# A change to a kernel

A Trainium2 kernel in raw Bass. Each change is traced through the code before it is run; then its result is given, and at the end why.

## The inputs

The reference program's inputs, by name, type and shape:

~~~text
x: float32 [2048, 64]
adj: int32 [2048, 2048]
L0_gnn_W: float32 [64, 64]
L0_gnn_a: float32 [128, 1]
L1_gnn_W: float32 [64, 64]
L1_gnn_a: float32 [128, 1]
L2_gnn_W: float32 [2, 64, 64]
L2_gnn_lin_w: float32 [2, 128, 32]
L2_gnn_lin_b: float32 [2, 32]
L2_gnn_attn: float32 [2, 32, 1]
L2_gnn_mlp_w: float32 [192, 64]
L2_gnn_mlp_b: float32 [64]
L3_gnn_w_k: float32 [64, 8]
L3_gnn_w_q: float32 [64, 8]
~~~

## The kernel

This version passes the check below. Parts that the changes do not touch are left out, as marked.

~~~python
import math
from contextlib import ExitStack
import concourse.bass as bass
from concourse import mybir
P = 128
N = 2048
F = 64
NB = N // P
CH = 1024
NCH = N // CH
CB = CH // P
HB = CB // 2
BANK = 512
U = 4
GAT = 4
# ... lines 16 to 18 left out
WIN = 32
# ... lines 20 to 22 left out
SPAN = WIN * EXPS * 128 * (1 - 2.0 ** -12)
SLOPE = 0.2
FIX = GAT
REACH = 8.1
LEAN = 5.5 * 128
PARTS = 3
KR = PARTS * PARTS * EMB
# ... lines 30 to 32 left out
for _name, _width in (("ident", P), ("center", P), ("pick", 2), ("wt", GAT * 2 * (F + 2)),
                      ("half", 2), ("win", WIN), ("wTt", GAT * P), ("av", GAT * 2), ("lwT", 2 * P), ("atv", 2),
# ... lines 35 to 41 left out
def program(nc, xT_d, cst_d, late_d, adjT_d, out_d):
# ... lines 43 to 46 left out
    with ctx:
        def sb(name, shape, dt=f32):
            return ctx.enter_context(nc.sbuf_tensor(name, shape, dt))
        def ps(name, shape):
            return ctx.enter_context(nc.psum_tensor(name, shape, f32))
        def sem(name):
            return ctx.enter_context(nc.semaphore(name))
# ... lines 54 to 61 left out
        aB = sb("aB", [P, N])
        KQ = wB[:].bitcast(bf16).rearrange("p (c t n) -> p c t n", c=NCH, t=2)
        accf = aB
        row3 = sb("row3", [PARTS, CH], bf16)
# ... lines 66 to 73 left out
        ident, center, pick = const("ident"), const("center"), const("pick")
        wt = const("wt").rearrange("p (l k) -> p l k", l=GAT)
        wt4 = const("wt").rearrange("p (l h f) -> p l h f", l=GAT, h=2)
        half = const("half")
        mw = const("mw").rearrange("p (t f) -> p t f", t=3)
        wkq, mb, win = const("wkq"), const("mb"), const("win")
        restore = const("restore")
        wTt = const("wTt")[0:F].rearrange("p (l k) -> p l k", l=GAT)
        av = const("av")[0:F].rearrange("p (l t) -> p l t", l=GAT)
        lwT = const("lwT")[0:32].rearrange("p (l k) -> p l k", l=2)
        atv, lbv = const("atv")[0:32], const("lbv")[0:32]
# ... lines 85 to 90 stand in the diff
        mhalf = sb("mhalf", [P, CB])
        lnS = sb("lnS", [P, 1])
        cb = sb("cb", [P, 2])
        x = sb("x", [P, NCH, BANK])
        xq = sb("xq", [P, NCH, BANK])
        hq = sb("hq", [P, NCH, BANK])
        g = sb("g", [P, NCH, BANK])
        h0 = sb("h0", [P, NCH, BANK])
        h1 = sb("h1", [P, NCH, BANK])
        sS = sb("sS", [P, BANK])
        pS = big[:, 5 * N:5 * N + CH].bitcast(f32)
# ... lines 102 to 107 left out
        sq = sb("sq", [P, NCH, BANK])
        Wh = [sb(f"Wh{k}", [P, NB, F]) for k in range(2)]
        level = sb("level", [P, NB, WIN], bf16)
        gridz = sb("gridz", [P, NB, WIN])
        code = gridz[:].rearrange("p b w -> p (b w)")
        uv = [sb(f"uv{k}", [P, NB, 2]) for k in range(2)]
        v8 = [sb(f"v8{k}", [P, NB]) for k in range(2)]
        v2 = [sb(f"v2{k}", [P, NB]) for k in range(2)]
        vext = sb("vext", [P, 2])
        rowx = sb("rowx", [2, 1])
        diag2 = sb("diag2", [2, 2])
        rng = sb("rng", [P, 4])
        wsq = sb("wsq", [F, FIX])
        normsq = sb("normsq", [P, FIX])
        norm = sb("norm", [P, FIX])
        bound = sb("bound", [P, FIX])
        step = sb("step", [P, FIX])
# ... lines 125 to 130 stand in the diff
        rr = sb("rr", [P, NB])
        ff = sb("ff", [P, NB])
        ffk = sb("ffk", [P, NB])
        wS = sb("wS", [P, CB])
        r1 = sb("r1", [P, CB])
        r2 = sb("r2", [P, CB])
        w3 = sb("w3", [P, NB, PARTS], bf16)
        kq = sb("kq", [P, CB, 2, EMB])
        kqr = sb("kqr", [P, CB, 2, EMB])
        parts = sb("parts", [P, CB, 2, PARTS, EMB], bf16)
        Kst = sb("Kst", [P, CB, KPAD], bf16)
# ... lines 142 to 149 left out
        X = [ps(f"X{k}", [P, CH]) for k in range(2)]
        PROD = [ps(f"PROD{k}", [P, BANK]) for k in range(2)]
        S = ps("S", [P, BANK])
        M = ps("M", [P, BANK])
# ... lines 154 to 163 left out
        consts = sem("consts")
# ... lines 165 to 181 left out
        wrow_ready = sem("wrow_ready")
        wB_psum = sem("wB_psum")
        wB_ready = sem("wB_ready")
# ... lines 185 to 190 left out
        level_ready = sem("level_ready")
        nv_param = sem("nv_param")
        wsquare_ready = sem("wsquare_ready")
        reachsq_ready = sem("reachsq_ready")
        reach_ready = sem("reach_ready")
        wsq_ready = sem("wsq_ready")
        norm_psum = sem("norm_psum")
        normsq_ready = sem("normsq_ready")
        norm_ready = sem("norm_ready")
        top_psum = sem("top_psum")
# ... lines 201 to 206 stand in the diff
        p_free = sem("p_free")
        p_added = sem("p_added")
        prod_done = sem("prod_done")
        s_copied = sem("s_copied")
        p_copied = sem("p_copied")
        sum_psum = sem("sum_psum")
        rec_ready = sem("rec_ready")
        rec_psum = sem("rec_psum")
        om_ready = sem("om_ready")
        t_ready = sem("t_ready")
# ... lines 217 to 244 left out
        q_psum = sem("q_psum")
        z_ready = sem("z_ready")
        zT_psum = sem("zT_psum")
        y_ready = sem("y_ready")
        out_ready = sem("out_ready")
        TURN = [(PROD[0], PROD[1]), (M, PROD[1])]
        LOWER = [(M, S), (M, PROD[1])]
        LAG = 5
        back = [X[0][:, BANK:CH], M[:]]
        ADD_BEHIND = ({3: (1,), 6: (4,), 8: (5,), 12: (10,)}, {3: (1,), 5: (2, 3), 7: (4,)})
# ... lines 255 to 261 stand in the diff
            return ((0, 1, 4, 5, 10), (0, 1, 2, 3, 4))[c_all % NCH]
        def first_sum(c_all):
            return next(k for k in range(1, NB, 2) if k not in added(c_all))
        def added_by(c_all, k):
            return ADDS * (c_all - 1) + max(added(c_all).index(k), 1)
        def kept(c, k):
            return att[c][:, (k + CB) % NB if c == 0 else k, :]
        def blocks(c, hh):
            return slice(CB * c + HB * hh, CB * c + HB * (hh + 1))
# ... lines 271 to 279 stand in the diff
            return (X[1][:, 0:BANK] if n % 2 == 0 else M, EB[n % 2])[hh]
        def slot(n):
            return stage[:, SLOT_OF[n], :] if SLOT_OF[n] < 8 else aB[:, CH:N].bitcast(i32)
        def uses(n):
            return sum(1 for m in range(n + 1) if SLOT_OF[m] == SLOT_OF[n])
        def by_dve(n):
            return n < NB and n % 3 == 0
        def copies_by_dve(n):
            return sum(1 for m in range(n + 1) if by_dve(m))
        def copies_by_act(n):
# ... lines 290 to 294 left out
        def feat(hh):
            return slice(F * hh, F * (hh + 1))
        def cols(c):
            return slice(c * CH, (c + 1) * CH)
        def half_cols(c, hh):
            return slice(c * CH + hh * BANK, c * CH + (hh + 1) * BANK)
# ... lines 301 to 308 left out
                        sp.wait_ge(adj8_dve, copies_by_dve(held[-1]))
                b = n % NB
                sp.dma_start(slot(n), adjT_d[b * P:(b + 1) * P, cols(n // NB)]).then_inc(ld_adj[SLOT_OF[n]], 16)
            sp.dma_start(late[:], late_d).then_inc(ld_late, 16)
            for c in range(NCH):
                sp.wait_ge(out_ready, c + 1)
                sp.dma_start(out_d[c], x[:, c, :]).then_inc(st_out, 16)
            sp.wait_ge(st_out, 16 * NCH)
        @block.gpsimd
        def _(pool):
# ... lines 319 to 324 stand in the diff
            pool.memset(Kst[:], 0.0).then_inc(consts, 1)
            pool.wait_ge(consts, N_C)
            n_root = [0]
            def inverse_root(dst, src):
                n_root[0] += 1
                pool.wait_ge(var_ready, n_root[0])
                pool.tensor_tensor(dst, src, mhalf[:], ALU.pow).then_inc(r_ready, 1)
            def below_one(c):
                pool.tensor_scalar(xq[:, c, :], x[:, c, :], -1.0, None, ALU.add).then_inc(xq_ready, 1)
            def mix_terms(c):
                pool.wait_ge(h0_ready, c + 1)
                pool.tensor_scalar(xq[:, c, :], h0[:, c, :], SLOPE, -(1 - SLOPE), ALU.mult, ALU.add).then_inc(xq_ready, 1)
# ... lines 337 to 341 left out
            pool.tensor_tensor(norm[:], normsq[:], mhalf[:, 0:FIX], ALU.pow).then_inc(norm_ready, 1)
# ... lines 343 to 358 left out
        def _(act):
            act.dma_start(cst[:], cst_d).then_inc(ld_c, 16)
            act.wait_ge(consts, N_C)
            def square(n):
                act.wait_ge(d_psum, n + 1)
                act.activation(sq[:, n % 2, :], centred(n)[:], ACT.Square).then_inc(sq_ready, 1)
            def w_row(n):
                act.wait_ge(wrow_psum, n + 1)
                act.activation(row3[:], EB[n % 2][:].bitcast(bf16)[0:PARTS, :], ACT.Copy).then_inc(wrow_ready, 1)
            def w_broadcast(n):
                c = n % 2
                act.wait_ge(wB_psum, n + 1)
                for hh in range(2):
                    act.activation(wB[:, half_cols(c, hh)], row_bank(n, hh)[:], ACT.Copy).then_inc(wB_ready, 1)
# ... lines 373 to 381 stand in the diff
                if t >= U:
                    act.wait_ge(p_free, (t - U) // 2 + 1)
                    if (t - U) % NB in added((t - U) // NB):
                        act.wait_ge(p_added, added_by((t - U) // NB, (t - U) % NB))
                    if (t - U) % NB >= NB - 2:
                        act.wait_ge(prod_done, (t - U) // NB + 1)
                act.activation(prob[:, t % U, :], X[t % 2][:], ACT.Exp, bias=v2[l % 2][:, k:k + 1]).then_inc(p_ready, 1)
            def sum_copy(l, c):
                act.wait_ge(p_free, (NCH * l + c + 1) * NB // 2)
                act.activation(sS[:], S[:], ACT.Copy).then_inc(s_copied, 1)
                act.wait_ge(prod_done, NCH * l + c + 1)
                act.activation(pS, PROD[c][:], ACT.Copy).then_inc(p_copied, 1)
            def elu_exp(l, c):
# ... lines 395 to 398 left out
                elif 5 <= n <= 6:
                    act.wait_ge(h_ready, n - 4)
                elif n == 7:
# ... lines 402 to 404 left out
                else:
                    ins = act.activation(eo, om, ACT.Exp, bias=lnS[:, 0:1])
# ... lines 407 to 422 left out
            def adjacency8(n):
                b, part = n % NB, cols(n // NB)
                act.wait_ge(adj_ready, n + 1)
                act.activation(adj[:, b, part], nadj[:, b, part], ACT.Identity, bias=1.0,
# ... lines 427 to 429 left out
            w_row(0)
            w_broadcast(0)
            adjacency8(4)
            adjacency8(5)
            w_row(1)
            w_broadcast(1)
            for n in range(7, NB):
                if not by_dve(n):
                    adjacency8(n)
            for l in range(GAT):
# ... lines 440 to 446 stand in the diff
                if l:
                    w_row(2 * l + 1)
                for k in range(NB):
                    exponential(l, 0, k)
                    if l == 0 and k % 2 and k < 12:
                        adjacency8(NB + 3 + k)
                        adjacency8(NB + 4 + k)
                    if l == 0 and k == 13:
# ... lines 455 to 460 stand in the diff
                    exponential(l, 1, k)
                    if k == 1:
                        sum_copy(l, 0)
                    if k == 6:
                        elu_exp(l, 0)
                    if k == 11 and l < 2:
                        square(2 * l + 2)
                    if k == 11 and l == 3:
                        square(2 * GAT - 2)
                    if k == 13 and l == 3:
# ... lines 471 to 479 left out
            def stored(c, k):
                s = NB * c + k
                act.wait_ge(s_ready, s + 1)
                act.activation(kept(c, k), X[s % 2][:], ACT.Copy).then_inc(s_stored, 1)
            def lower_row(c):
                act.wait_ge(low_psum, c + 1)
                for b in range(2):
                    act.activation(accf[:, half_cols(c, b)], LOWER[c][b][:], ACT.Copy).then_inc(low_ready, 1)
# ... lines 488 to 495 left out
            def reciprocal_copy(c):
                act.wait_ge(rowrec_psum, c + 1)
                act.activation(recB[c], (M, X[0])[c][:, 0:BANK], ACT.Copy).then_inc(recB_ready, 1)
# ... lines 499 to 505 left out
            square(2 * GAT - 1)
# ... lines 507 to 536 left out
        def _(pe):
            pe.wait_ge(consts, N_C)
# ... lines 539 to 547 left out
            for l in range(GAT):
# ... lines 549 to 552 left out
            def repeat(bank_of, count):
                for _ in range(count):
                    pe.matmul(bank_of[:, 0:BANK], bigI[:], nadj[:, 0, 0:BANK], start=True, stop=True)
            def centre(n):
# ... lines 557 to 559 left out
                elif n % 2 == 0:
# ... lines 561 to 593 left out
            def w_rows(n):
                c = n % 2
                pe.wait_ge(w3_ready, n + 1)
                for b in range(CB):
                    last = pe.transpose(EB[c][:].bitcast(bf16)[0:PARTS, b * P:(b + 1) * P], w3[:, CB * c + b, :], identb[:])
                last.then_inc(wrow_psum, 1)
            def w_broadcast(n):
                c = n % 2
                pe.wait_ge(wrow_ready, n + 1)
                for hh in range(2):
                    last = pe.matmul(row_bank(n, hh)[:], ones3[:], row3[:, hh * BANK:(hh + 1) * BANK], start=True, stop=True)
# ... lines 605 to 610 stand in the diff
                    last = pe.matmul(EB[c][feat(hh), bb * P:(bb + 1) * P], col, ident, start=True, stop=True)
                last.then_inc(rb_psum, 1)
            def reach_row():
                pe.wait_ge(vext_ready, 1)
                pe.wait_ge(p_copied, 5)
                pe.transpose(PROD[0][0:2, 0:P], vext[:], ident).then_inc(vrow_psum, 1)
            def reach_spread():
                pe.wait_ge(diag_ready, 1)
                pe.matmul(PROD[0][:, 0:2], onef2[:], diag2[:], start=True, stop=True).then_inc(range_psum, 1)
            def early_levels(l, lo, hi):
                pe.wait_ge(level_ready, 2 * l)
                pe.wait_ge(wh_ready, 2 * (2 * l + 1))
                for jb in range(lo, hi):
                    for q in range(4):
                        pe.matmul(M[WIN * q:WIN * (q + 1), :], level[:, jb, :],
                                  adj[:, jb, q * BANK:(q + 1) * BANK], start=jb == 0, stop=False)
            def top_levels(l):
                pe.wait_ge(level_ready, 2 * l + 1)
                pe.wait_ge(wB_ready, 2 * (2 * l + 1))
                for jb in range(CB if l else 0, NB):
                    if l == 0:
                        chunk_levels(0, jb)
                        continue
                    for q in range(4):
                        last = pe.matmul(M[WIN * q:WIN * (q + 1), :], level[:, jb, :],
                                         adj[:, jb, q * BANK:(q + 1) * BANK], start=jb == 0, stop=jb == NB - 1)
                if l:
                    last.then_inc(top_psum, 1)
                if l == 2:
                    root_broadcast(0)
                elif l:
                    repeat(X[0], 4)
# ... lines 643 to 649 stand in the diff
                else:
                    pe.wait_ge(adj8_act, copies_by_act(NB * c + jb))
                for q in range(2 * c, 2 * c + 2):
                    last = pe.matmul(M[WIN * q:WIN * (q + 1), :], level[:, jb, :],
# ... lines 654 to 663 stand in the diff
            def mask(l, c, k):
                t = NB * (NCH * l + c) + k
                pe.wait_ge(x_written, t + 1)
                for hh in range(2):
                    for side in range(2):
                        last = pe.matmul(X[t % 2][feat(side), hh * BANK:(hh + 1) * BANK], bigI[:, feat(side)],
                                         nadj[:, k, half_cols(c, hh)], start=False, stop=True, skip_group_check=True)
                last.then_inc(x_masked, 1)
            def products(l, c, k):
                t = NB * (NCH * l + c) + k
                pe.wait_ge(p_ready, t + 1)
                for hh in range(2):
                    last = pe.matmul(PROD[c][feat(hh), :], Wh[l % 2][:, k, :], prob[:, t % U, hh * BANK:(hh + 1) * BANK],
# ... lines 677 to 681 left out
            def sums(l, c, k):
# ... lines 683 to 690 left out
                for strip in range(4):
                    tile, hh = t - 1 + strip // 2, strip % 2
                    src = acc[c] if tile == t - 1 and k - 1 in added(c_all) else prob[:, tile % U, :]
                    last = pe.matmul(S[32 * strip:32 * strip + 32, :], onesf[:, 0:32],
                                     src[:, hh * BANK:(hh + 1) * BANK], start=k == first_sum(c_all),
# ... lines 696 to 751 left out
            pe.matmul(X[1][:, 0:FIX], onesf[0:F, 0:1].broadcast_to([F, P]), wsq[:], start=True,
                      stop=True).then_inc(norm_psum, 1)
            for n in range(NCH):
                features(n)
            for n in range(NCH):
                w_rows(n)
                w_broadcast(n)
            for l in range(GAT):
                top_levels(l)
                if l:
                    w_rows(2 * l + 1)
                repeat(M, 17 if l else 8)
# ... lines 764 to 770 stand in the diff
                    for p in range(NB // 2):
                        k = 2 * p
                        if p == 0 and l == 2:
                            pe.wait_ge(h0_ready, c + 1)
                        if c and p == NB // 2 - 1:
                            pe.wait_ge(p_ready, NB * (NCH * l + c + 1))
                            sums(l, c, k + 1)
                            products(l, c, k)
                            total(l, 1)
                            products(l, c, k + 1)
                            continue
                        if l == 0 and c == 0:
                            products(0, 0, k)
                            products(0, 0, k + 1)
                            if p == 6:
                                shift_products(0, 2, 4)
# ... lines 787 to 793 left out
                                mask(0, 1, 0)
                                mask(0, 1, 1)
                            continue
                        for i in range(2):
                            products(l, c, k + i)
                            if p < NB // 2 - 1:
                                mask(l, c, k + 2 + i)
                            else:
                                mask(l, 1, i)
                        sums(l, c, k + 1)
# ... lines 804 to 810 stand in the diff
                            total(l, 0)
                        if p == 1:
                            reciprocal_rows(l, 0)
                        if l < 2:
                            if p == 4:
                                centre(2 * l + 2)
                            if p == 5:
                                variances(2 * l + 2)
                        if l < 3:
                            if p == 2 and l == 2:
# ... lines 821 to 837 left out
                if l == 3:
                    repeat(X[0], 2)
# ... lines 840 to 842 left out
                if l < 2:
# ... lines 844 to 851 left out
                    repeat(X[0], 2)
                if l == 2:
# ... lines 854 to 857 left out
                    repeat(X[0], 4)
            def score(s):
# ... lines 860 to 862 left out
                for hh in range(2):
                    pe.matmul(X[s % 2][:, hh * BANK:(hh + 1) * BANK], bigI[:], nadj[:, jb, half_cols(c, hh)],
                              start=True, stop=False)
                for hh in range(2):
                    last = pe.matmul(X[s % 2][:, hh * BANK:(hh + 1) * BANK],
                                     KQ[0:KPAD, jb // CB, 1, (jb % CB) * P:(jb % CB + 1) * P],
                                     KQ[0:KPAD, c, 0, hh * BANK:(hh + 1) * BANK], start=False, stop=True)
# ... lines 870 to 882 left out
            def propagate(out, c, src, jb):
                for hh in range(2):
                    last = pe.matmul(out[feat(hh), :], src[:, jb, :], kept(c, jb)[:, hh * BANK:(hh + 1) * BANK],
# ... lines 886 to 892 left out
            def row_totals(c):
                pe.wait_ge(rowsum_ready, c + 1)
                for bb in range(HB):
                    last = pe.matmul((M, X[0])[c][:, 2 * bb:2 * bb + 2], sT[:, bb * P:(bb + 1) * P],
                                     ident[:, F - 1::F], start=True, stop=True)
                last.then_inc(rowsum_psum, 1)
            def spread_totals(c):
                pe.wait_ge(rowrec_ready, c + 1)
                for b in range(CB):
                    hh, bb = b % 2, b // 2
                    col = rec8[:, b:b + 1].broadcast_to([P, F])
                    last = pe.matmul((M, X[0])[c][feat(hh), bb * P:(bb + 1) * P], col, ident, start=True, stop=True)
                last.then_inc(rowrec_psum, 1)
            def turn(n):
# ... lines 907 to 909 left out
                for bb in range(HB):
                    rows = z[n % 2][:, bb * P:(bb + 1) * P]
                    if n < NCH:
                        last = pe.matmul(back[n % 2][:, bb * P:(bb + 1) * P], rows, restore, start=True, stop=True)
                    else:
                        last = pe.transpose(back[n % 2][:, bb * P:(bb + 1) * P], rows, ident)
# ... lines 916 to 965 left out
            for q in range(1, 4):
                for c in range(NCH):
                    n = NCH * q + c
                    for jb in range(NB):
# ... lines 970 to 977 left out
                        last = propagate(PROD[c] if q % 2 == 0 else X[1][:, c * BANK:(c + 1) * BANK], c, Y[(q + 1) % 2], jb)
# ... lines 979 to 989 left out
        def _(dve):
            steps = [0]
            def link(ins):
                steps[0] += 1
                ins.then_inc(dve_step, 1)
                dve.wait_ge(dve_step, steps[0])
# ... lines 996 to 1000 left out
            def split(src, dst):
                link(dve.tensor_copy(dst[0], src))
                link(dve.tensor_tensor(r1[:], src, dst[0], ALU.subtract))
                link(dve.tensor_copy(dst[1], r1[:]))
                link(dve.tensor_tensor(r2[:], r1[:], dst[1], ALU.subtract))
# ... lines 1006 to 1009 left out
            def variance(n):
                c = n % 2
                dve.wait_ge(var_psum, n + 1)
                dve.tensor_scalar(var[:, CB * c:CB * (c + 1)].rearrange("p (h b) -> p h b", h=2),
                                  sums_of(n)[:, 300:300 + CB].rearrange("p (b h) -> p h b", h=2), 1.0 / F, 1e-5,
                                  ALU.mult, ALU.add).then_inc(var_ready, 1)
# ... lines 1016 to 1019 left out
            def features(n):
# ... lines 1021 to 1025 left out
                for i in range(2):
                    raw = feature_block(n, i)[:, :, :, F:F + 2]
                    if lf < 3:
                        scale = quarter(rr, c, i).unsqueeze(3).broadcast_to([P, 2, 2, 2])
                        link(dve.tensor_tensor(dst[:, :, i, :, :], raw, scale, ALU.mult))
                    else:
                        link(dve.tensor_copy(dst[:, :, i, :, :], raw))
            def feature_rows(n, i):
# ... lines 1034 to 1036 left out
                if lf < 3:
                    scale = quarter(rr, c, i).unsqueeze(3).broadcast_to([P, 2, 2, F])
                    ins = dve.tensor_tensor(dst, raw, scale, ALU.mult)
# ... lines 1040 to 1042 left out
            def row_parts(n):
                lf, c = n // 2, n % 2
                u = uv[lf % 2][:, CB * c:CB * (c + 1), 0]
                if lf < 2:
                    link(dve.tensor_scalar(wS[:], u, -(1 - SLOPE), None, ALU.mult))
                else:
                    link(dve.tensor_scalar(wS[:], u, cb[:, lf - 2:lf - 1], -(1 - SLOPE), ALU.add, ALU.mult))
                signal(split(wS[:], [w3[:, CB * c:CB * (c + 1), k] for k in range(PARTS)]), w3_ready, n + 1)
            def value_levels(l):
# ... lines 1052 to 1054 left out
                dve.tensor_scalar(v8[par][:], v, 1 - SLOPE, None, ALU.mult)
                dve.tensor_scalar(v2[par][:], v, SLOPE, None, ALU.mult)
            def block_levels(l, lo, hi):
                v = uv[l % 2][:, lo:hi, 1]
                link(dve.scalar_tensor_tensor(gridz[:, lo:hi, :], v.unsqueeze(2).broadcast_to([P, hi - lo, WIN]),
                                              istep[:, l:l + 1], win.unsqueeze(1).broadcast_to([P, hi - lo, WIN]),
                                              ALU.mult, ALU.add))
                dve.tensor_scalar(level[:, lo:hi, :].bitcast(i16), gridz[:, lo:hi, :], 0.0, float(TOP), ALU.max,
                                  ALU.min).then_inc(level_ready, 1)
            def reach_maximum():
                dve.wait_ge(wsquare_ready, 1)
                link(dve.tensor_reduce(rowsq[:], g[:].rearrange("p c (b f) -> p (c b) f", f=F), AX.X, ALU.add))
                dve.tensor_reduce(vext[:, 0:1], rowsq[:], AX.X, ALU.max)
                dve.tensor_reduce(vext[:, 1:2], rowsq[:], AX.X, ALU.max).then_inc(vext_ready, 1)
            def reach_diagonal():
                dve.wait_ge(vrow_psum, 1)
                link(dve.tensor_reduce(rowx[:], PROD[0][0:2, 0:P], AX.X, ALU.max))
                dve.tensor_scalar(diag2[:], ident[0:2, 0:2], rowx[:], None, ALU.mult).then_inc(diag_ready, 1)
            def reach_square():
                dve.wait_ge(range_psum, 1)
                dve.tensor_scalar(rng[:, 0:1], PROD[0][:, 0:1], 1e-30, None, ALU.max).then_inc(reachsq_ready, 1)
            def reach_bound():
                dve.wait_ge(reach_ready, 1)
                link(dve.tensor_tensor(reach[:], reach[:], rng[:, 0:1], ALU.mult))
                link(dve.tensor_scalar(reach[:], reach[:], (1 - SLOPE) * 1.001 / REACH, SLOPE, ALU.mult, ALU.add))
                link(dve.tensor_scalar(bound[:, 3:4], bound[:, 3:4], reach[:], None, ALU.mult))
                link(dve.tensor_scalar(step[:, 3:4], bound[:, 3:4], 2.0 / SPAN, None, ALU.mult))
                link(dve.reciprocal(istep[:, 3:4], step[:, 3:4]))
# ... lines 1083 to 1088 stand in the diff
                dve.tensor_tensor(wsq[:], dst, dst, ALU.mult).then_inc(wsq_ready, 1)
            def weight_norms():
                dve.wait_ge(norm_psum, 1)
                dve.tensor_scalar(normsq[:], X[1][:, 0:FIX], 1e-30, None, ALU.max).then_inc(normsq_ready, 1)
            def value_bounds():
                dve.wait_ge(norm_ready, 1)
                link(dve.tensor_tensor(bound[:], norm[:], normsq[:], ALU.mult))
                link(dve.tensor_scalar(bound[:], bound[:], REACH, None, ALU.mult))
                link(dve.tensor_scalar(step[:], bound[:], 2.0 / SPAN, None, ALU.mult))
                link(dve.reciprocal(istep[:], step[:]))
# ... lines 1099 to 1104 stand in the diff
                                  ALU.min).then_inc(code_ready, 1)
            def low_rows(l, c, hh):
# ... lines 1107 to 1124 stand in the diff
                c_all = NCH * l + c
                t = NB * c_all + k
                dve.wait_ge(p_ready, t + 1)
                if k == 1:
                    ins = dve.tensor_tensor(acc[c], prob[:, (t - 1) % U, :], prob[:, t % U, :], ALU.add)
                else:
                    dve.wait_ge(p_added, added_by(c_all, k) - 1)
                    ins = dve.tensor_tensor(acc[c], acc[c], prob[:, t % U, :], ALU.add)
                ins.then_inc(p_added, 1)
            def reciprocals(l, c):
                n = NCH * l + c
                dve.wait_ge(sum_psum, n + 1)
                dve.reciprocal(rec8[:], EA[c][:, 0:CB]).then_inc(rec_ready, 1)
            def falling(l, c):
# ... lines 1139 to 1141 left out
                dve.scalar_tensor_tensor(om, pS, 0.0, EA[c][:], ALU.min, ALU.mult).then_inc(om_ready, 1)
            def rising(l, c):
                dve.wait_ge(rec_psum, NCH * l + c + 1)
                dve.wait_ge(p_copied, NCH * l + c + 1)
                signal(dve.scalar_tensor_tensor(rp, pS, 0.0, EA[c][:], ALU.max, ALU.mult), rp_ready, NCH * l + c + 1)
            def shifted(l, c):
                n = NCH * l + c
                s = 1.0 if l < 2 else 1 - SLOPE
                dve.wait_ge(xq_ready, min(n, 4 + c) + 1)
                signal(dve.scalar_tensor_tensor(tb, rp, s, xq[:, c, :], ALU.mult, ALU.add), t_ready, n + 1)
            def activated(l, c):
                n = NCH * l + c
                dve.wait_ge(e_ready, n + 1)
                ins = dve.tensor_tensor((x, x, h1)[l][:, c, :], tb, eo, ALU.add)
                if l < 2:
                    signal(ins, x_new, n + 1)
                else:
                    signal(ins, h_ready, n - 3)
            def input_rows(c):
                dve.wait_ge(rb_psum, c + 1)
                signal(dve.tensor_tensor(h0[:, c, :], g[:, c, :], EB[c][:], ALU.mult), h0_ready, c + 1)
            def mlp_rows(c):
                dve.wait_ge(ld_late, 16)
                dve.wait_ge(mlp_psum, c + 1)
                ins = dve.scalar_tensor_tensor(x[:, c, :], EB[c][:], mb, x[:, c, :], ALU.add, ALU.add)
                signal(ins, x_new, 2 * 2 + c + 1)
            def norms(c):
                dve.wait_ge(kq_psum, c + 1)
                dve.wait_ge(r_ready, 7 + 2 * c)
                b = slice(CB * c, CB * (c + 1))
                link(dve.tensor_tensor(var[:, b].rearrange("p (h b) -> p h b", h=2),
                                       EB[c][:, 0:CB].rearrange("p (b h) -> p h b", h=2),
                                       rr[:, b].rearrange("p (h b) -> p h b", h=2), ALU.mult))
                link(dve.tensor_tensor(var[:, b], var[:, b], rr[:, b], ALU.mult))
                dve.tensor_scalar(var[:, b], var[:, b], 1e-24, None, ALU.max).then_inc(var_ready, 1)
            def keys_scaled(c):
                dve.wait_ge(r_ready, 8 + 2 * c)
                b = slice(CB * c, CB * (c + 1))
                link(dve.tensor_tensor(ff[:, b], ff[:, b], rr[:, b], ALU.mult))
                link(dve.tensor_scalar(ffk[:, b], ff[:, b], 1.0 / math.sqrt(EMB), None, ALU.mult))
# ... lines 1182 to 1185 left out
                dve.tensor_tensor(new[:, :, :, 0, :], raw[:, :, :, 0:EMB], spread(ffk), ALU.mult)
                link(dve.tensor_tensor(new[:, :, :, 1, :], raw[:, :, :, EMB:], spread(ff), ALU.mult))
            def keys_split(c):
                link(dve.tensor_copy(parts[:, :, :, 0, :], kq[:]))
                link(dve.tensor_tensor(kqr[:], kq[:], parts[:, :, :, 0, :], ALU.subtract))
                link(dve.tensor_copy(parts[:, :, :, 1, :], kqr[:]))
                link(dve.tensor_tensor(kqr[:], kqr[:], parts[:, :, :, 1, :], ALU.subtract))
                link(dve.tensor_copy(parts[:, :, :, 2, :], kqr[:]))
                if c:
                    dve.wait_ge(kT_psum, c)
                Ks = Kst[:, :, 0:KR].rearrange("p n (a r) -> p n a r", a=PARTS)
                Qs = Qst[:, :, 0:KR].rearrange("p n (a b e) -> p n a b e", a=PARTS, b=PARTS)
                for t in range(PARTS):
# ... lines 1199 to 1201 left out
            def first_rows(c):
                dve.wait_ge(y0_psum, c + 1)
                b = slice(CB * c, CB * (c + 1))
# ... lines 1205 to 1208 left out
                dve.tensor_tensor(new, old, scale, ALU.mult).then_inc(y0_ready, 1)
            dve.wait_ge(consts, N_C)
            dve.wait_ge(ld_c, 16)
            dve.tensor_copy(identb[:], ident).then_inc(dve_const, 1)
            dve.tensor_scalar(bigI[:], ident, BIG, None, ALU.mult).then_inc(dve_const, 1)
# ... lines 1214 to 1217 left out
            for hh in range(2):
                dve.tensor_copy(wt4[feat(hh), :, hh, F:F + 2],
                                M[feat(hh), 16:16 + 2 * GAT].rearrange("p (l t) -> p l t", l=GAT)).then_inc(prep_ready, 1)
            weight_squares()
            dve.memset(Qst[:], 0.0).then_inc(dve_const, 1)
            def mask_words(n):
                dve.wait_ge(ld_adj[SLOT_OF[n]], 16 * uses(n))
                dve.tensor_scalar(nadj[:, n % NB, cols(n // NB)], slot(n), 0, -1.0, ALU.is_gt, ALU.add).then_inc(adj_ready, 1)
# ... lines 1226 to 1250 left out
            for l in range(GAT):
# ... lines 1252 to 1256 left out
                    for i in range(2):
                        feature_rows(2 * l + 1, i)
                    if l < 3:
                        shifted(l - 1, 1)
                if l == 0:
                    for n in range(NB - 1, NB + 2):
                        mask_words(n)
                top_codes(l + 2 if l else 1, slice(0, P if l else P // 2))
                if l == 0:
                    for n in range(NB + 2, NB + 4):
# ... lines 1267 to 1279 stand in the diff
                        if k <= 10:
                            for n in range(NB + (5 if k > 1 else 4) + k, NB + 6 + (k if k else -1)):
                                mask_words(n)
                        if k == 13:
                            top_codes(2, slice(P // 2, P))
                        if k == NB - 1:
                            for hh in range(2):
                                target_first(0, 1, hh)
                                target_second(0, 1, hh)
                        continue
                    for i in ADD_BEHIND[0].get(k, ()):
# ... lines 1291 to 1298 stand in the diff
                    exponents(l, 1, k)
                    for i in ADD_BEHIND[1].get(k, ()):
                        accumulate(l, 1, i)
                    if k == 4:
                        reciprocals(l, 0)
                    if k == 5:
                        falling(l, 0)
                    if k == 6:
                        rising(l, 0)
                    if l == 2:
                        if k == 1:
                            reach_maximum()
                        if k == 8:
                            reach_diagonal()
                        if k == 11:
                            reach_square()
                        if k == 14:
# ... lines 1316 to 1321 stand in the diff
                    if l < 2:
                        if k == 13:
                            clip(2 * l + 2)
                        if k == 15:
                            variance(2 * l + 2)
                    if l == 3:
                        if k == 11:
                            mlp_rows(0)
                        if k == 13:
                            clip(6)
# ... lines 1332 to 1349 left out
                if l == 2:
                    activated(l, 1)
# ... lines 1352 to 1356 left out
            def maxima(c, k):
                s = NB * c + k
                dve.wait_ge(s_stored, s + 1)
                if k:
                    ins = dve.tensor_tensor(accf[:, cols(c)], accf[:, cols(c)], kept(c, k), ALU.max)
# ... lines 1362 to 1364 left out
            def column_max(c):
                dve.wait_ge(maxT_psum, c + 1)
                for b in range(2):
                    ins = dve.tensor_reduce(vm[:, HB * b:HB * (b + 1)], TURN[c][b][:].rearrange("p (b n) -> p b n", b=HB),
                                            AX.X, ALU.max)
                link(ins)
                signal(dve.tensor_scalar(vm[:], vm[:], -1.0, None, ALU.mult), vm_ready, c + 1)
            def lowered(c, k):
                dve.wait_ge(low_ready, 2 * (c + 1))
                dve.tensor_tensor(kept(c, k), kept(c, k), accf[:, cols(c)], ALU.add).then_inc(s_lowered, 1)
            def row_reciprocals(c):
# ... lines 1376 to 1378 left out
                dve.reciprocal(rec8[:], (M, X[0])[c][:, 0:CB]).then_inc(rowrec_ready, 1)
            def scaled(n):
# ... lines 1381 to 1387 left out
                src = PROD[c][:] if q % 2 == 0 else X[1][:, c * BANK:(c + 1) * BANK]
                ins = dve.tensor_tensor(z[n % 2], src, recB[c], ALU.mult)
                signal(ins, z_ready, n + 1)
                if q % 2:
                    coef = (0.5, 1.0 / 6.0)[q // 2]
                    ins = dve.scalar_tensor_tensor(x[:, c, :], z[n % 2], coef, x[:, c, :], ALU.mult, ALU.add)
                    if q == 3:
                        ins.then_inc(out_ready, 1)
                    else:
                        link(ins)
            def restored(c):
                dve.wait_ge(restored_psum, c + 1)
                signal(dve.tensor_tensor(x[:, c, :], x[:, c, :], S[:], ALU.add), x_restored, c + 1)
# ... lines 1401 to 1424 left out
            for k in range(NB):
# ... lines 1426 to 1428 left out
                if k == 12:
                    scaled(0)
            restored(0)
            row_reciprocals(1)
            for n in range(1, 4 * NCH):
                scaled(n)
                if n == 1:
                    restored(1)
def kernel(**inputs):
# ... lines 1438 to 1444 left out
    def put(name, value, rows=slice(None)):
        to, table = (late, LATE) if name in LATE else (cst, CONST)
        at, width = table[name]
        to[rows, at:at + width] = value
# ... lines 1449 to 1454 left out
    for hh in range(2):
        rows = slice(F * hh, F * (hh + 1))
        wide = np.zeros((F, GAT, 2, F + 2), dtype=np.float32)
        wide[:, :, hh, 0:F] = w.transpose(1, 0, 2)
        put("wt", wide.reshape(F, -1), rows)
        both = np.zeros((F, 3, 2, F), dtype=np.float32)
        both[:, :, hh, :] = a["L2_gnn_mlp_w"].reshape(3, F, F).transpose(1, 0, 2)
        put("mw", both.reshape(F, -1), rows)
        pair = np.zeros((F, 2, 2 * EMB), dtype=np.float32)
        pair[:, hh, :] = np.concatenate([a["L3_gnn_w_k"], a["L3_gnn_w_q"]], axis=1)
        put("wkq", pair.reshape(F, -1), rows)
        put("half", np.arange(2) == hh, rows)
        put("mb", a["L2_gnn_mlp_b"].reshape(F, 1), rows)
    restore = np.eye(P)
    for hh in range(2):
# ... lines 1470 to 1472 left out
    put("win", LOW + SPAN / 2 - np.arange(WIN) * (EXPS * 128))
    wT = w.transpose(2, 0, 1)
    put("wTt", np.concatenate([wT, wT], axis=2).reshape(F, -1), slice(0, F))
    av = np.zeros((F, GAT, 2), dtype=np.float32)
    for l, name in enumerate(("L0_gnn_a", "L1_gnn_a")):
        av[:, l, :] = a[name].reshape(2, F).T
    put("av", av.reshape(F, -1), slice(0, F))
    put("lwT", a["L2_gnn_lin_w"].transpose(2, 0, 1).reshape(32, -1), slice(0, 32))
    put("atv", a["L2_gnn_attn"][:, :, 0].T, slice(0, 32))
    put("lbv", a["L2_gnn_lin_b"].T, slice(0, 32))
    arrays = {
        "xT": a["x"].reshape(NCH, 2, BANK, F).transpose(0, 1, 3, 2).reshape(NCH, P, BANK),
# ... lines 1485 to 1492 left out
    out = nc.dram_tensor("out", (NCH, P, BANK), mybir.dt.float32, kind="ExternalOutput").ap()
# ... lines 1494 to 1496 left out
    return outT.reshape(NCH, 2, F, BANK).transpose(0, 1, 3, 2).reshape(N, F)
~~~

## The check

Each version is built for the chip and then run in the instruction-level simulator with its race detector on. The run must end, and the outputs must be finite and agree with the reference within bounds. A version can fail by a data race, a semaphore race, a deadlock, NaN or inf, wrong values, a read of memory that it has not written, or a refusal by the build. The simulator fills memory that was never written with NaN and refuses most reads of bytes that still belong to an earlier tile.

## Change 1, to the kernel above

~~~diff
--- before.py
+++ after.py
@@ -85,6 +85,9 @@
         identb = sb("identb", [P, P], bf16)
         bigI = sb("bigI", [P, P], bf16)
         ones3 = sb("ones3", [PARTS, P], bf16)
+        minus3 = sb("minus3", [PARTS, P], bf16)
+        cFull = sb("cFull", [P, P])
+        cLow = sb("cLow", [P, P])
         onesf = sb("onesf", [P, F])
         onef2 = sb("onef2", [2, P])
         c16 = sb("c16", [P, P])
@@ -125,6 +128,7 @@
         istep = sb("istep", [P, FIX])
         nvs = sb("nvs", [P, GAT])
         nvb = sb("nvb", [P, GAT])
+        nvb2 = sb("nvb2", [P, GAT])
         rowsq = sb("rowsq", [P, NB])
         reach = sb("reach", [P, 1])
         var = sb("var", [P, NB])
@@ -201,6 +205,9 @@
         code_ready = sem("code_ready")
         nv_psum = sem("nv_psum")
         nv_ready = sem("nv_ready")
+        c_scaled = sem("c_scaled")
+        first_psum = sem("first_psum")
+        first_low = sem("first_low")
         x_written = sem("x_written")
         x_masked = sem("x_masked")
         p_ready = sem("p_ready")
@@ -255,7 +262,7 @@
         ADDS = 4
         SLOT_OF = [n % SLOTS for n in range(NB)] + [(7, 8, 4, 5, 6)[j % 5] for j in range(NB)]
         block = ctx.enter_context(nc.Block())
-        N_C = 7
+        N_C = 8
         def added(c_all):
             if c_all == 0:
                 return ()
@@ -271,9 +278,11 @@
         def bank(c, hh):
             return (EA, EB)[hh][c]
         def shift_bank(l, q):
-            if l == 0 and q >= 2:
+            if q >= 2:
                 return (PROD[1], M)[q - 2][:]
-            return X[q // 2][:, (q % 2) * BANK:(q % 2 + 1) * BANK]
+            return X[0][:, q * BANK:(q + 1) * BANK]
+        def shift_count(l, q):
+            return q + 1 if l == 0 else 2 * l + q + 1
         def row_bank(n, hh):
             if n < NCH:
                 return bank(n % 2, hh)
@@ -319,6 +328,7 @@
             pool.memset(onesf[:], 1.0).then_inc(consts, 1)
             pool.memset(mhalf[:], -0.5).then_inc(consts, 1)
             pool.memset(ones3[:], 1.0).then_inc(consts, 1)
+            pool.memset(minus3[:], -1.0).then_inc(consts, 1)
             pool.memset(onef2[:], 1.0).then_inc(consts, 1)
             pool.memset(c16[:], 2.0 ** -16).then_inc(consts, 1)
             pool.memset(lnS[:], math.log(1 - SLOPE)).then_inc(consts, 1)
@@ -373,9 +383,14 @@
             def shift_rows(l, lo, hi):
                 act.wait_ge(nv_param, 1 + l // 3)
                 for q in range(lo, hi):
-                    act.wait_ge(nv_psum, 4 * l + q + 1)
+                    act.wait_ge(nv_psum, shift_count(l, q))
                     act.activation(aB[:, q * BANK:(q + 1) * BANK], shift_bank(l, q),
                                    ACT.Identity, bias=nvb[:, l:l + 1], scale=nvs[:, l:l + 1]).then_inc(nv_ready, 1)
+            def first_low_rows(l):
+                for hh in range(2):
+                    act.wait_ge(first_psum, 4 * (l - 1) + hh + 1)
+                    act.activation(aB[:, half_cols(0, hh)], X[1][:, hh * BANK:(hh + 1) * BANK], ACT.Identity,
+                                   bias=nvb2[:, l:l + 1]).then_inc(first_low, 1)
             def exponential(l, c, k):
                 t = NB * (NCH * l + c) + k
                 act.wait_ge(x_masked, t + 1)
@@ -440,7 +455,10 @@
                 if l == 0:
                     adjacency8(NB)
                     adjacency8(NB + 1)
-                shift_rows(l, 0, 4 if l else 2)
+                if l:
+                    first_low_rows(l)
+                else:
+                    shift_rows(0, 0, 2)
                 if l == 0:
                     adjacency8(NB + 2)
                     adjacency8(NB + 3)
@@ -455,6 +473,8 @@
                         shift_rows(0, 2, 4)
                     if k == 3 and l:
                         w_broadcast(2 * l + 1)
+                    if k == 5 and l:
+                        shift_rows(l, 2, 4)
                     if k == 14 and l == 2:
                         feature_squares()
                 for k in range(NB):
@@ -605,6 +625,8 @@
                 last.then_inc(wB_psum, 1)
             def root_broadcast(c):
                 pe.wait_ge(wB_ready, 2 * (4 + c + 1))
+                if c:
+                    pe.wait_ge(nv_ready, shift_count(2, 2))
                 for b in range(CB):
                     hh, bb = b // HB, b % HB
                     col = rr[:, CB * c + b:CB * c + b + 1].broadcast_to([P, F])
@@ -643,7 +665,10 @@
                 else:
                     for hh in range(2):
                         repeat(X[1][:, hh * BANK:(hh + 1) * BANK], 1)
-                shift_products(l, 0, 4 if l else 2)
+                if l:
+                    first_targets(l)
+                else:
+                    shift_products(0, 0, 2)
             def chunk_levels(c, jb):
                 if by_dve(NB * c + jb):
                     pe.wait_ge(adj8_dve, copies_by_dve(NB * c + jb))
@@ -654,10 +679,22 @@
                                      adj[:, jb, q * BANK:(q + 1) * BANK], start=jb == 0, stop=jb == NB - 1)
                 if jb == NB - 1:
                     last.then_inc(top_psum, 1)
+            def first_targets(l):
+                pe.wait_ge(wrow_ready, 2 * l + 1)
+                for hh in range(2):
+                    pe.matmul(X[1][:, hh * BANK:(hh + 1) * BANK], minus3[:], row3[:, hh * BANK:(hh + 1) * BANK],
+                              start=True, stop=False)
+                pe.wait_ge(c_scaled, l)
+                pe.wait_ge(code_ready, l + 2)
+                for t, scaled in ((1, cLow), (0, cFull)):
+                    for hh in range(2):
+                        rows = slice(WIN * hh, WIN * (hh + 1))
+                        pe.matmul(X[t][:, hh * BANK:(hh + 1) * BANK], scaled[rows, :], code[rows, :],
+                                  start=t == 0, stop=True).then_inc(first_psum, 1)
             def shift_products(l, lo, hi):
                 pe.wait_ge(code_ready, l + 2 if l or lo else 1)
                 if lo:
-                    pe.wait_ge(wB_ready, 4)
+                    pe.wait_ge(wB_ready, 4 * (l + 1))
                 for q in range(lo, hi):
                     rows = slice(WIN * q, WIN * (q + 1))
                     pe.matmul(shift_bank(l, q), c16[rows, :], code[rows, :], start=True, stop=True).then_inc(nv_psum, 1)
@@ -764,7 +801,8 @@
                 if l == 0:
                     chunk_levels(1, 0)
                     chunk_levels(1, 1)
-                pe.wait_ge(nv_ready, 4 * (l + 1) if l else 2)
+                if l == 0:
+                    pe.wait_ge(nv_ready, 2)
                 mask(l, 0, 0)
                 mask(l, 0, 1)
                 for c in range(NCH):
@@ -804,7 +842,9 @@
                         if c == 0:
                             if p == 0 and l:
                                 w_broadcast(2 * l + 1)
-                            if p == 2 and l == 2:
+                            if p == 2:
+                                shift_products(l, 2, 4)
+                            if p == 3 and l == 2:
                                 root_broadcast(1)
                             continue
                         if p == 0:
@@ -1083,6 +1123,14 @@
                 dve.tensor_scalar(nvs[:, 3:4], step[:, 3:4], -1.0, None, ALU.mult)
                 signal(dve.scalar_tensor_tensor(nvb[:, 3:4], step[:, 3:4], float(LOW * WIN + LEAN), bound[:, 3:4],
                                                 ALU.mult, ALU.add), nv_param, 2)
+                offset_parts(slice(3, 4))
+            def offset_parts(part):
+                link(dve.tensor_scalar(nvb2[:, part], nvb[:, part], SLOPE, None, ALU.mult))
+            def scaled_ones(l):
+                if l > 1:
+                    dve.wait_ge(first_psum, 4 * (l - 1))
+                dve.tensor_scalar(cFull[:], c16[:], nvs[:, l:l + 1], None, ALU.mult)
+                dve.tensor_scalar(cLow[:], c16[:], nvs[:, l:l + 1], SLOPE, ALU.mult, ALU.mult).then_inc(c_scaled, 1)
             def weight_squares():
                 dve.wait_ge(prep_ready, 3)
                 dst = wt4[0:F, 0:FIX, 0, F + 1:F + 2].rearrange("p l t -> p (l t)")
@@ -1099,6 +1147,7 @@
                 dve.tensor_scalar(nvs[:, 0:FIX], step[:], -1.0, None, ALU.mult)
                 signal(dve.scalar_tensor_tensor(nvb[:, 0:FIX], step[:], float(LOW * WIN + LEAN), bound[:], ALU.mult,
                                                 ALU.add), nv_param, 1)
+                offset_parts(slice(0, FIX))
             def top_codes(n, rows):
                 dve.wait_ge(top_psum, n)
                 dve.tensor_scalar(code[rows, :], M[rows, :].bitcast(i32), float(LOW * 2 ** 16), float(TOP * 2 ** 16), ALU.max,
@@ -1107,18 +1156,24 @@
                 return sq[:, hh, :] if l == 0 and c == 0 else tbuf[:, hh * BANK:(hh + 1) * BANK]
             def target_first(l, c, hh):
                 b = half_cols(c, hh)
-                dve.wait_ge(nv_ready, 4 * l + 2 * c + hh + 1)
+                dve.wait_ge(nv_ready, shift_count(l, 2 * c + hh))
                 dve.wait_ge(wB_ready, 2 * (2 * l + c) + hh + 1)
                 link(dve.scalar_tensor_tensor(low_rows(l, c, hh), aB[:, b], SLOPE, wB[:, b], ALU.mult, ALU.subtract))
             def target_second(l, c, hh):
                 b = half_cols(c, hh)
                 link(dve.tensor_tensor(aB[:, b], aB[:, b], low_rows(l, c, hh), ALU.min))
+            def first_rows_of(l, hh):
+                b = half_cols(0, hh)
+                dve.wait_ge(first_psum, 4 * (l - 1) + 2 + hh + 1)
+                dve.wait_ge(first_low, 2 * (l - 1) + hh + 1)
+                link(dve.scalar_tensor_tensor(aB[:, b], X[0][:, hh * BANK:(hh + 1) * BANK], nvb[:, l:l + 1], aB[:, b],
+                                              ALU.add, ALU.min))
             def exponents(l, c, k):
                 t = NB * (NCH * l + c) + k
+                if k == 0 and c == 0 and l:
+                    dve.wait_ge(wB_ready, 4 * l + 2)
                 if k >= 2 or c:
                     dve.wait_ge(p_ready, t - 1)
-                elif k == 1:
-                    dve.wait_ge(nv_ready, 4 * (l + 1) if l else 2)
                 dve.scalar_tensor_tensor(X[t % 2][:], wB[:, cols(c)], v8[l % 2][:, k:k + 1], aB[:, cols(c)], ALU.max,
                                          ALU.add).then_inc(x_written, 1)
             def accumulate(l, c, k):
@@ -1267,13 +1322,14 @@
                         mask_words(n)
                 if l == 2:
                     input_rows(0)
-                if l == 1:
-                    activated(l - 1, 1)
                 if l:
                     row_parts(2 * l + 1)
                 for hh in range(2):
-                    target_first(l, 0, hh)
-                    target_second(l, 0, hh)
+                    if l:
+                        first_rows_of(l, hh)
+                    else:
+                        target_first(l, 0, hh)
+                        target_second(l, 0, hh)
                 for k in range(NB):
                     exponents(l, 0, k)
                     if l == 0:
@@ -1291,8 +1347,8 @@
                         accumulate(l, 0, i)
                     if k in (5, 9, 11, 13):
                         (target_second if k in (9, 13) else target_first)(l, 1, k // 10)
-                    if k == 1 and l == 2:
-                        activated(1, 1)
+                    if k == 1 and l in (1, 2):
+                        activated(l - 1, 1)
                     if k == 11 and l == 2:
                         input_rows(1)
                 for k in range(NB):
@@ -1316,6 +1372,8 @@
                             reach_bound()
                     if k == 7:
                         shifted(l, 0)
+                    if l < 3 and k == 15:
+                        scaled_ones(l + 1)
                     if l < 3:
                         if k == 8:
                             activated(l, 0)
~~~

### Trace

1. Hunks in order.
 - 85/125: new SBUF `minus3` [3,128] bf16, `cFull` and `cLow` [128,128], `nvb2` [128,4].
 - 201: new semaphores `c_scaled`, `first_psum`, `first_low`.
 - 255/319: `N_C` 7 to 8; one more Pool memset on `consts`.
 - 271: `shift_bank` gives `PROD[1]`, `M` for q = 2, 3 in every layer; new `shift_count`.
 - 373/440/455: ACT gains `first_low_rows`; for l ≥ 1, `shift_rows(l, 2, 4)` moves to after `exponential(l, 0, 5)`.
 - 605: `root_broadcast(1)` waits on `nv_ready`.
 - 643/654: PE `first_targets` writes X[1], X[0]; the `wB_ready` threshold in `shift_products` becomes `4 * (l + 1)`.
 - 764: the PE wait on `nv_ready` before the first masks stays only for l = 0.
 - 804: PE calls `shift_products(l, 2, 4)` at c = 0, p = 2; `root_broadcast(1)` moves to p = 3.
 - 1083/1099: DVE `offset_parts`, `scaled_ones`.
 - 1107: `target_first` waits `shift_count`; `first_rows_of` added; the wait list of `exponents` changes.
 - 1267/1291/1316: DVE call sites; `activated(l - 1, 1)` moves to k = 1; `scaled_ones(l + 1)` at c = 1, k = 15.

2. Constants and space. `consts` gains one increment from `pool.memset(minus3[:], -1.0).then_inc(consts, 1)`, and every waiter uses `N_C`, now 8. The new buffers take 256 + 512 + 512 + 16 = 1296 bytes per partition. The total cannot be formed from the printed allocations, and the growth is small.

3. Numbering of `nv_psum` and `nv_ready`. Layer 0 gives 4 increments (q = 0 to 3). Layers 1 to 3 give two each: counts 5, 6, then 7, 8, then 9, 10. `shift_count(1, 2)` = 2 + 2 + 1 = 5, `shift_count(3, 3)` = 6 + 3 + 1 = 10. The numbers agree.

4. Numbering of `first_psum`. `first_targets` increments in the order cLow hh 0, cLow hh 1, cFull hh 0, cFull hh 1, so layer 1 gives 1, 2, 3, 4. ACT waits `4 * (l - 1) + hh + 1`, which is 1, 2. DVE waits `4 * (l - 1) + 2 + hh + 1`, which is 3, 4. `first_low` gives two per layer and DVE waits `2 * (l - 1) + hh + 1`. All match.

5. Are `cFull` and `cLow` written before use? `scaled_ones(1)` runs on DVE at l = 0, c = 1, k = 15, and increments `c_scaled` on the second instruction of the pair. PE waits `c_scaled` ≥ l. The rewrite for l = 2 waits `first_psum` ≥ 4, the end of the layer 1 readers. For l = 3 the column `nvs[:, 3:4]` comes from `reach_bound` at k = 14 of layer 2, ahead of k = 15. `nvb2` is finished by `link` in `offset_parts`, ahead of `c_scaled`, which PE awaits before producing `first_psum` for ACT. These reads are ordered.

6. X[1] in layer 1: `minus3` starts the bank with `start=True, stop=False`, then cLow adds with `start=t == 0`, false for t = 1. For hh = 1 the stationary rows are 0 to 2 for `minus3` and 32 to 63 for `cLow`, so two row tiles write one bank. The Trainium skill's PSUM page states that different row tiles must not access one bank at the same time and that software must keep them apart. Between the two stand the waits on `c_scaled` and `code_ready` and a matmul on hh = 0, none of which signals completion of the `minus3` matmul. This stays an open risk, possible rather than certain.

7. X[0] and X[1] reuse. `exponents` at k = 0 overwrites X[0], read last by `first_rows_of`, which is linked on DVE. At k = 1 it overwrites X[1], read by `first_low_rows`, and DVE already waited on both `first_low` counts. The removed wait `elif k == 1: dve.wait_ge(nv_ready, ...)` guarded the old X[1] readers; for l ≥ 1 `first_low` replaces it, and for l = 0 `target_first` waits `nv_ready` 1 and 2.

8. The delayed half of the shift in layer 1: is every waiter behind its producer? The chain for columns of c = 1:
 - PE produces `nv_psum` 5 and 6 only in `shift_products(l, 2, 4)` under `if p == 2:` in c = 0; `top_levels` now calls `first_targets(l)` instead.
 - ACT produces `nv_ready` 5 and 6 in `shift_rows(l, 2, 4)` under `if k == 5 and l:`.
 - DVE consumes `nv_ready` in `target_first`.

9. DVE side at l = 1, c = 0. After `exponents(l, 0, k)` comes `if k in (5, 9, 11, 13):` and `(target_second if k in (9, 13) else target_first)(l, 1, k // 10)`. At k = 5 this is `target_first(1, 1, 0)`, whose first line is `dve.wait_ge(nv_ready, shift_count(l, 2 * c + hh))`, with q = 2: `nv_ready` ≥ 5. Layer 0 left it at 4. DVE therefore stops there having issued `exponents(1, 0, 0)` to `exponents(1, 0, 5)`. `x_written` stands at 32 + 6 = 38.

10. ACT side. `exponential(1, 0, 5)` waits `x_masked` ≥ 38, and mask 5 was issued at p = 1 (`mask(l, c, k + 2 + i)` with k = 2, i = 1). It proceeds. Then `shift_rows(1, 2, 4)` waits `nv_psum` ≥ 5, and ACT stops until PE runs `shift_products`.

11. PE side. At p = 2, k = 4: `products(1, 0, 4)`, then `mask(1, 0, 6)`, then `products(1, 0, 5)`, `mask(1, 0, 7)`, `sums`, and only after these the `if c == 0:` block with `shift_products`. `mask(1, 0, 6)` has t = 32 + 6 = 38 and executes `pe.wait_ge(x_written, t + 1)`, that is 39. The thirty-ninth increment belongs to `exponents(1, 0, 6)`, behind the DVE wait of step 9.

12. Does another line break the ring? `exponents` is the only printed incrementer of `x_written`, one per call. The layer 0 branch that calls `shift_products(0, 2, 4)` at p == 6 ends in `continue` and serves only l = 0. The `p == 2` call cannot be overtaken, since the PE stream waits in order at mask 6. The ring is DVE (`nv_ready` 5) on ACT (`nv_psum` 5) on PE (`x_written` 39) on DVE. It holds on every schedule because each link is fixed by stream order.

13. Could the `wB_ready` wait in `shift_products` stall earlier? ACT runs `w_broadcast(3)` after `exponential(1, 0, 3)`, which needs mask 3, issued at p = 0. PE sends its broadcast at p = 0. `wB_ready` reaches 8 without help from the ring, so this wait passes.

14. Was the ring absent before? The old ACT call `shift_rows(l, 0, 4 if l else 2)` preceded the exponential loop, and the old PE `shift_products(l, 0, 4 ...)` sat in `top_levels`, so `nv_ready` for q = 2 was already on its way before mask 0. The change moved PE's producer behind mask 6 in p = 2 and left the consumer at k = 5.

15. Other moved work: `root_broadcast(1)` at p = 3 waits `nv_ready` ≥ 7 in layer 2, never reached. `activated(l - 1, 1)` at k = 1 comes before the ring; its `e_ready` producer is in unprinted lines.

16. Weighing: the three-engine ring in layer 1 at k = 5 is certain from the printed lines. The row-tile pairing of step 6 occurs sooner in layer 1 but is only possible. The forecast is that the run comes to a stop in layer 1 with DVE, ACT and PE waiting on one another.

Verdict before the run: it deadlocks (chance of passing: 3 in 100).

### Result

The version failed with a data race.

~~~text
PsumBankConflict: PSUM bank conflict (core 0): PE WRITE(X1) and the earlier PE WRITE(X1) both use PSUM bank 3, partitions 0-31, and nothing orders them: the earlier instruction is PE instruction #501 and engine PE is only synchronized with PE instructions through #495. PSUM collision: two Tensor Engine matmuls from different row tiles (stationary operands at SBUF partitions 0 and 32, tiling mode 32x128) write the same PSUM bank quadrant (partitions 0-127 and 0-127) without ordering. The PE array runs different row tiles of one tiling mode concurrently; on trn2 this is NRT error 1004 (PSUM_COLLISION) at 4 or more fp32 columns per matmul and silently wrong sums at 1-2 columns.
Prior Instruction I-1616 :  PE Matmult out=[dt.float32@X1_set+512:[[1024, 128], [1, 512]]] in=[dt.bfloat16@row3_set+512:[[1024, 3], [1, 512]], dt.bfloat16@minus3_set:[[128, 3], [1, 128]]] start_tensor_calc=True stop_tensor_calc=False tile_size=(32, 128) tile_position=(0, 0) 
Current Instruction I-1620 :  PE Matmult out=[dt.float32@X1_set+512:[[1024, 128], [1, 512]]] in=[dt.float32@gridz_set+16384:[[512, 32], [1, 512]], dt.float32@cLow_set+4096:[[128, 32], [1, 128]]] start_tensor_calc=False stop_tensor_calc=True tile_size=(32, 128) tile_position=(32, 0)  update:S[first_psum]++1
~~~

## Trying a fix

Step 6: #501 is the `minus3` matmul for hh = 1, I-1616; I-1620 is `cLow` from partition 32, with nothing ordering the pair in X1. PE must await completion of both `minus3` matmuls. Steps 8 to 12 hold too: with the consumer left at k = 5, `shift_products` must precede mask 6, hence p = 1.

~~~diff
--- before.py
+++ after.py
@@ -207,4 +207,5 @@
         nv_ready = sem("nv_ready")
         c_scaled = sem("c_scaled")
+        minus_psum = sem("minus_psum")
         first_psum = sem("first_psum")
         first_low = sem("first_low")
@@ -683,6 +684,8 @@
                 pe.wait_ge(wrow_ready, 2 * l + 1)
                 for hh in range(2):
-                    pe.matmul(X[1][:, hh * BANK:(hh + 1) * BANK], minus3[:], row3[:, hh * BANK:(hh + 1) * BANK],
-                              start=True, stop=False)
+                    last = pe.matmul(X[1][:, hh * BANK:(hh + 1) * BANK], minus3[:], row3[:, hh * BANK:(hh + 1) * BANK],
+                                     start=True, stop=False)
+                last.then_inc(minus_psum, 1)
+                pe.wait_ge(minus_psum, l)
                 pe.wait_ge(c_scaled, l)
                 pe.wait_ge(code_ready, l + 2)
@@ -843,5 +846,5 @@
                             if p == 0 and l:
                                 w_broadcast(2 * l + 1)
-                            if p == 2:
+                            if p == 1:
                                 shift_products(l, 2, 4)
                             if p == 3 and l == 2:
~~~

The last `minus3` matmul raises `minus_psum` once per layer, so waiting for l orders both before `cLow`. At p = 1 the shift follows mask 5; its `wB_ready` wait needs only exponential 3, and ACT then supplies `nv_ready` before DVE needs it. `PROD[1]` and `M` are freed by the same waits as before. The main risk is the moved `activated` at k = 1, whose unprinted partners might object; one more semaphore is small. Chance of passing: 76 in 100.

The patched version passed the check.

The run confirms an order that the race detector accepts and no stop in layer 1; the patched version was not run on a chip. The wait on `minus_psum` cures the fault, giving up any overlap of the `minus3` matmuls with later ones. The `p == 1` hunk was not tested alone.

The forecast's "before DVE needs it" is false: `target_first` at k = 5 waits until ACT, after exponential 5, runs `shift_rows`. "Needs only exponential 3" omits `wB_psum` 4. The worry about `activated` guessed at left-out lines.

## Why change 1 failed

The rule comes from the Trainium skill's PSUM page: different row tiles must not use one bank at the same time, and software must keep them apart. An increment attached to the matmul itself fires at its completion, so a wait on it gives that order.

Before the change, `X[1]` met two row tiles as well, from `ones3` and `c16`, but `top_levels` waited on `wB_ready`, which ACT raises only after the `ones3` matmuls complete.

The chip is exposed too: the PSUM page reports error 1004 at 4 or more fp32 columns, and these have 512. Whether the two would overlap in time here is not run.

The trace in hindsight. Step 6 found the exact pair and noted that no wait "signals completion of the `minus3` matmul", then closed on "possible rather than certain". Step 16 ranked it below the ring on that ground. What went unchecked was whether overlap in time matters to this checker. The check includes a race detector, and the message objects to missing order, not to an observed overlap. The printed waits are the same on every schedule, so the missing order is certain. `first_targets(1)` is also issued before the layer 1 masks, so it is met before the ring.

The ring of steps 8 to 12 recounts correctly: `nv_ready` 5, `nv_psum` 5, `x_written` 39 against 38 issued. The failing run stopped before it, so it is not run. The patched version lacks it: at `p == 1` PE issues `shift_products` after mask 5, which needs `x_written` 38, and before mask 6.

To carry over. When matmuls of one tiling mode whose stationary operands lie in different row tiles write the same quadrant of one PSUM bank, whether they accumulate or overwrite, look for a semaphore wait that shows the earlier matmul complete, on its own increment or a later matmul's, direct or through an engine that waited for it, or for an explicit drain of PE. If neither such a wait nor a drain stands between them, count the fault as certain for an ordering checker and rank it by where it is issued.
